# A change to a kernel

A Trainium2 kernel in raw Bass. Each change is traced through the code before it is run; then its result is given, and at the end why.

## The inputs

The reference program's inputs, by name, type and shape:

~~~text
x: float32 [64, 32, 512]
ctx_1024: float32 [64, 257, 512]
L0_xattn_W_out: float32 [512, 512]
L0_xattn_b_out: float32 [512]
L0_attn_Wd_q_w: float32 [512, 256]
L0_attn_Wd_q_b: float32 [256]
L0_attn_Wu_q_w: float32 [256, 512]
L0_attn_Wu_q_b: float32 [512]
L0_attn_Wq_r_w: float32 [256, 512]
L0_attn_Wq_r_b: float32 [512]
L0_attn_Wk_r_w: float32 [512, 512]
L0_attn_Wk_r_b: float32 [512]
L0_attn_Wd_kv_w: float32 [512, 256]
L0_attn_Wd_kv_b: float32 [256]
L0_attn_Wu_k_w: float32 [256, 512]
L0_attn_Wu_k_b: float32 [512]
L0_attn_Wu_v_w: float32 [256, 512]
L0_attn_Wu_v_b: float32 [512]
L0_attn_Wo_w: float32 [512, 512]
L0_attn_Wo_b: float32 [512]
L0_ffn_Wg: float32 [512, 8]
L0_ffn_bg: float32 [8]
L0_ffn_W1: float32 [8, 512, 512]
L0_ffn_b1: float32 [8, 512]
L0_ffn_W2: float32 [8, 512, 512]
L0_ffn_b2: float32 [8, 512]
~~~

## The kernel

This version passes the check below. Parts that the changes do not touch are left out, as marked.

~~~python
from contextlib import ExitStack
import numpy as np
import concourse.bass as bass
from concourse import mybir
F32, F32R, BF16 = mybir.dt.float32, mybir.dt.float32r, mybir.dt.bfloat16
I32, U32 = mybir.dt.int32, mybir.dt.uint32
ALU, ACT, AX = mybir.AluOpType, mybir.ActivationFunctionType, mybir.AxisListType
P = 128
B, S, D = 64, 32, 512
J = 257
H, HD = 16, 32
G, HL = D // P, P // HD
BT = P // S
T = B * S // P
C2 = (J - 1) // P
DQ = 256
E, FI = 8, 512
SLOTS = T + E - 1
SW = 24
EARLY = 2
BIG = 4096
EPS = 1e-5
XSCALE = float(HD) ** -0.5
# ... lines 24 to 41 left out
def angles():
    pos = (np.arange(P) % S).astype(np.float32)[:, None]
    ids = np.arange(D // 2, dtype=np.float32)
# ... lines 45 to 65 left out
IN_ROW_AT = 90112
def constant_table():
# ... lines 68 to 71 left out
    parts = {
        "ident": np.eye(P),
        "ones": np.ones((P, E)),
        "iota": np.tile(np.arange(P), (P, 1)),
# ... lines 76 to 78 left out
        "latent": (p[:, None] % S == np.arange(S)[None, :]),
        "ofbatch": (p[:, None] // S == np.arange(BT)[None, :]),
        "rope": np.tile(rope, (1, 2)),
        "before": (p[:, None] < p[None, :]),
        "all": np.ones((P, P)),
# ... lines 84 to 90 left out
class Until:
    def __init__(self, engine):
        self.engine, self.passed = engine, {}
    def wait_ge(self, signal, value):
        if value > self.passed.get(signal.name, 0):
            self.passed[signal.name] = value
            self.engine.wait_ge(signal, value)
class Own:
    def __init__(self, results):
        self.results, self.count = results, 0
    def done(self, instruction):
        instruction.then_inc(self.results, 1)
        self.count += 1
        return self.count
def tile_at(step, offset, later=(0, 0)):
    for t in (T - 2, T - 1):
        if step == TILE * (t + 1) + offset + later[t - T + 2]:
            return t
    t, rest = divmod(step - offset, TILE)
    return t - 1 if rest == 0 and 1 <= t <= T - 2 else -1
def part_at(step, offset, parts, later=(0, 0)):
    for part in range(parts):
        t = tile_at(step, offset + part, later)
# ... lines 114 to 118 left out
def program(nc, ins, out, const_at, x2_dram, norm3_dram):
    ctx = ExitStack()
    attention, crossing = ExitStack(), ExitStack()
    def signal(name):
        return ctx.enter_context(nc.semaphore(name))
    def sb(name, shape, dt=F32, stack=ctx):
        return stack.enter_context(nc.sbuf_tensor(name, shape, dt))
    def sba(name, shape, dt=F32):
        return sb(name, shape, dt, attention)
    far_end = nc.sbuf_top
    def sbx(name, shape, dt=F32):
        return crossing.enter_context(nc.sbuf_tensor(name, shape, dt, side="right"))
    kept_columns = const_at["minushalf"][1]
    consts = sb("consts", [P, kept_columns])
    running = sb("running", [P, E])
# ... lines 134 to 140 stand in the diff
        a, b = const_at[name]
        return consts[:, a:b] if b <= kept_columns else consts_1[:, a - kept_columns:b - kept_columns]
    ident, latent, rope = const("ident"), const("latent"), const("rope")
    samehead = sba("samehead", [P, G, HL, HD])
    last_t = sba("last_t", [P, G, B])
# ... lines 146 to 161 left out
    k_block = sba("k_block", [P, G, BT, HL, S])
    soft_block = sba("soft_block", [P, H, BT, S])
# ... lines 164 to 178 left out
    logits, top = sba("logits", [P, E]), sba("top", [P, 8])
    top_at, expert = sba("top_at", [P, 8], U32), sba("expert", [P, 1])
    context = [sbx(f"context{i}", [P, C2, D]) for i in range(4)]
    k_t = [sbx(f"k_t{i}", [P, 2, J]) for i in range(2)]
# ... lines 183 to 188 stand in the diff
    rot_bias = sba("rot_bias", [P, 2, 2, ROPE])
    rot_q, rot_k = sba("rot_q", [P, 2, 2, ROPE]), sba("rot_k", [P, G, 2, ROPE])
    down = [x_pair, late[:, 4:6, :]]
    staged_c, staged_d = sbx("staged_c", [P, G, D]), late[:, 0:4, :]
# ... lines 193 to 199 left out
    psum = [ctx.enter_context(nc.psum_tensor(f"bank{i}", [P, 512], F32)) for i in range(4)]
    att_bank, banks = psum[0], psum[1:4]
# ... lines 202 to 209 left out
    def rows16(t_):
        return t_[:, :].rearrange("p (n j) -> p n j", j=S)
    def per_row(s_):
        return s_[:, :].unsqueeze(2).broadcast_to([P, H, S])
# ... lines 214 to 235 left out
        signal(n) for n in ("inverted", "plast_placed", "inv_placed", "spread_done", "inv_spread", "spread_used", "att_added", "att_used"))
# ... lines 237 to 244 left out
        signal(n) for n in ("self_scored", "soft_shifted", "soft_exped", "soft_summed", "soft_scaled", "soft_turned", "soft_placed"))
# ... lines 246 to 248 left out
    norm3_turned, x3_moved, gate_done, gate_used, chosen_made, rank_done, rank_used = (
        signal(n) for n in ("norm3_turned", "x3_moved", "gate_done", "gate_used", "chosen_made", "rank_done", "rank_used"))
    unit_done, weight_hi, weight_lo = signal("unit_done"), signal("weight_hi"), signal("weight_lo")
    down_moved, k_summed, bias_moved = signal("down_moved"), signal("k_summed"), signal("bias_moved")
    columns_made, SUM_Q, ROT_Q, ROT_K, ROT_B = signal("columns_made"), 1, 4, 7, 10
# ... lines 254 to 260 stand in the diff
            return weight_lo, CUTS.index((kind, c)) + 1
        return {"down": down_moved, "k": k_summed, "bias": bias_moved}[kind], c + 1
    bank_of = {"queries": 0, "spread": 0, "xout": 0, "norm": 1, "qkv0": 1, "qkv2": 1, "out": 2, "inv": 1, "gate": 0, "av": 0, "qkv1": 2, "q": 1, "k": 0, "norm3": 1, "rank": 0, "qkv3": 0, "self": 1}
    step_of = {"queries": QUERIES, "spread": SPREAD, "inv": SPREAD_INV, "xout": XOUT, "norm": TURN1, "qkv0": QKV, "qkv1": QKV + 4, "qkv2": QKV + 8, "qkv3": QKV + 12,
               "q": TURN_Q, "k": TURN_K, "self": SELF, "av": AV, "out": OUT, "norm3": TURN3, "gate": GATE, "rank": RANK}
    later_of = {"out": LATER["OUT"], "norm3": LATER["TURN3"], "gate": LATER["GATE"], "rank": LATER["RANK"]}
    def stage_step(stage, t):
        return step_of[stage] + TILE * (t + 1) + (later_of.get(stage, (0, 0))[t - T + 2] if t >= T - 2 else 0)
    emptied = {"queries": queries_placed, "spread": spread_used, "inv": att_used, "xout": x1_made, "norm": norm_lo, "q": q2_moved, "self": soft_shifted, "av": self_lo,
               "out": x2_made, "norm3": x3_moved, "gate": gate_used, "rank": rank_used}
    last_bank = banks[(bank_of["queries"] + 1) % 3]
    units_of_bank = [[n for n, at in enumerate(UNIT_AT) if n % 3 == bank_of["queries"] and (at > TILE + TILE + QUERIES) == after] for after in (False, True)]
    def attended_self(t):
        if t == T - 1:
            return scores[:, :, 0:P].rearrange("p b (g i) -> p g b i", g=G)
        return grid4(banks[bank_of["av"]])
# ... lines 277 to 280 left out
    def bank_before(stage, t):
        uses = [(stage_step(s, u), s, u) for s in bank_of for u in range(max(t - 5, 0), min(t + 6, T))
                if bank_of[s] == bank_of[stage] and stage_step(s, u) < stage_step(stage, t)]
        return max(uses)[1:] if uses else None
    x_rows = ins["x"].rearrange("b s d -> (b s) d").rearrange("(t p) d -> t p d", p=P)
    def sync_program():
        sp, until = nc.sync, Until(nc.sync)
# ... lines 288 to 307 left out
        sp.dma_start(consts[:, :], ins["const"][:, 0:kept_columns]).then_inc(const_loaded, 16)
        load_keys(0)
        sp.dma_start(last_rows[0:B, :], ins["ctx_1024"][:, J - 1, :]).then_inc(last_loaded, 16)
# ... lines 311 to 322 left out
        sp.dma_start(consts_1[:, :], ins["const"][:, a:b]).then_inc(tables_loaded, 16)
        a, b = const_at["before"][0], const_at["samehead"][1]
        sp.dma_start(tables[:, 0:b - a], ins["const"][:, a:b]).then_inc(tables_loaded, 16)
        for step in range(LAST_STEP):
# ... lines 327 to 353 left out
            if step == STEPS * (B + 1):
                until.wait_ge(attended, 2 * B)
                until.wait_ge(plast_kept, 2 * B)
                until.wait_ge(scored, 2 * B)
                until.wait_ge(k_last_moved, 2 * B)
                for e in range(EARLY):
                    load_expert(sp, e)
    def tensor_program():
        pe, until = nc.tensor, Until(nc.tensor)
# ... lines 363 to 469 left out
        def stages(step):
# ... lines 471 to 535 left out
            if t >= 0:
# ... lines 537 to 542 left out
                if t == T - 1:
                    for pair in range(2):
                        until.wait_ge(prob_moved[pair], B)
# ... lines 546 to 579 left out
            if t >= 0:
# ... lines 581 to 583 left out
                pe.matmul(bank[:, E:2 * E], before_and_all[:, 1, :], chosen_one[:, :], start=True, stop=True).then_inc(rank_done, 1)
# ... lines 585 to 608 left out
    def scalar_program():
        act, until = nc.scalar, Until(nc.scalar)
        def broadcast(dst, name):
            src = ins[name]
            act.dma_start(dst, src.unsqueeze(0).broadcast_to([P, src.shape[0]])).then_inc(small_loaded, 16)
        def place_queries(t):
            until.wait_ge(queries_turned, t + 1)
            until.wait_ge(scored, 2 * BT * t)
            act.activation(q_t[:, :, :, :].rearrange("p g b i -> p (g b i)"), banks[bank_of["queries"]][:, :], ACT.Copy,
                           scale=XSCALE).then_inc(queries_placed, 1)
        def cut(dst, src):
            act.activation(dst, src, ACT.Copy).then_inc(weight_hi, 1)
        def scale(x, dst, n, done):
            act.activation(dst, x, ACT.Identity, bias=shift[n][:, :], scale=rstd[n][:, :]).then_inc(done, 1)
# ... lines 623 to 638 left out
        def move_prob(b, pair):
            until.wait_ge(prob_turned, 2 * b + pair + 1)
            until.wait_ge(attended, 2 * b - 1 + pair)
            act.activation(prob_t[pair][:, :, :, :].rearrange("p g c n -> p (g c n)"), scores[:, 2 * pair, :], ACT.Copy).then_inc(prob_moved[pair], 1)
# ... lines 643 to 652 left out
        def stages(step):
# ... lines 654 to 657 left out
            if t >= 0:
                until.wait_ge(att_used, t + 1)
                until.wait_ge(xout_done, t)
                act.activation(op_hi[OP_ATT][:, :, :], split3(att_w), ACT.Copy).then_inc(att_hi, 1)
            t = tile_at(step, SCALE1)
            if t >= 0:
# ... lines 664 to 667 left out
                scale(x_tile[t % 4][:, :], norm_w[:, :], "s", normed_s)
            t = tile_at(step, TURN1)
            if t >= 0:
                until.wait_ge(norm_turned, t + 1)
                until.wait_ge(qkv_done, 4 * t)
                act.activation(op_hi[OP_NORM][:, :, :], split3(banks[bank_of["norm"]]), ACT.Copy).then_inc(norm_hi, 1)
            t = tile_at(step, TURN_Q + 1)
            if t >= 0:
                until.wait_ge(q_turned, t + 1)
                until.wait_ge(self_scored, t)
                act.activation(q2_t[:, :], banks[bank_of["q"]][:, :], ACT.Copy, scale=SSCALE).then_inc(q2_moved, 1)
            t = tile_at(step, TURN_K + 1)
            if t >= 0:
# ... lines 681 to 683 left out
                for hl in (1, 3):
                    rows = slice(hl * HD, (hl + 1) * HD)
                    src = banks[bank_of["k"]][rows, :].rearrange("p (g b j) -> p g b j", g=G, b=BT)
                    done = act.activation(k_block[rows, :, :, hl, :], src, ACT.Copy)
# ... lines 688 to 693 left out
            if 0 <= t < T - 1:
# ... lines 695 to 697 left out
                rows = slice(bl * S, (bl + 1) * S)
                act.activation(soft_block[rows, :, bl, :], soft_t[rows, :].rearrange("p (h i) -> p h i", h=H), ACT.Copy).then_inc(soft_placed, 1)
            t = tile_at(step, AV + 1)
            if t >= 0:
                until.wait_ge(av_done, t + 1)
                until.wait_ge(out_done, t)
                act.activation(by_batch(op_hi[OP_SELF]), attended_self(t), ACT.Copy).then_inc(self_hi, 1)
            t = tile_at(step, SCALE3, LATER["SCALE3"])
            if t >= 0:
# ... lines 707 to 711 left out
                scale(x_tile[t % 4][:, :], norm3[:, :], "r", normed_r)
            t = tile_at(step, TURN3 + 1, LATER["TURN3"])
            if t >= 0:
                until.wait_ge(norm3_turned, t + 1)
                until.wait_ge(gate_done, t)
# ... lines 717 to 722 stand in the diff
                              allow_slow_non_contiguous=True).then_inc(low_loaded, 16)
        def load_small():
            broadcast(bias_xout[:, :], "L0_xattn_b_out")
            broadcast(bias_g[:, :], "L0_ffn_bg")
# ... lines 727 to 734 left out
        scale(by_head(x_tile[0][:, :]), by_group(norm_x[:, :]), "x", normed_x)
        place_queries(0)
        until.wait_ge(last_turned, 1)
        act.activation(last_t[:, :, :].rearrange("p g b -> p (g b)"), last_bank[:, 0:G * B], ACT.Copy).then_inc(last_ready, 1)
        for step in range(LAST_STEP):
            b, k = divmod(step, STEPS)
            if k == MAX_AT[0] and b < B:
# ... lines 742 to 747 left out
            if k == MAX_AT[1] and b < B:
                exp(b, 2)
                exp(b, 3)
            if k == TURN_P_AT[0] and b < B and 0 not in DVE_PROB:
                move_prob(b, 0)
            if k == TURN_P_AT[1] and b < B and 1 not in DVE_PROB:
                move_prob(b, 1)
            t = b // BT
            if step % TILE == SCALE_X and t + 1 < T:
                until.wait_ge(rstd_x, t + 2)
                until.wait_ge(queries_turned, t + 1)
                scale(by_head(x_tile[(t + 1) % 4][:, :]), by_group(norm_x[:, :]), "x", normed_x)
# ... lines 760 to 768 left out
    def vector_program():
        dve, until, own = nc.vector, Until(nc.vector), dve_results
        def measure(x, n, done):
            a = own.done(dve.bn_stats(stats[n][:, :], x))
            until.wait_ge(dve_own, a)
            dve.bn_aggr(mean_var[n][:, :], stats[n][:, :]).then_inc(done, 1)
        def cut(kind, c, dst, src, high):
            until.wait_ge(weight_hi, CUTS.index((kind, c)) + 1)
            dve.tensor_tensor(dst, src, high.bitcast(F32), ALU.subtract).then_inc(weight_lo, 1)
        def set_up(n):
# ... lines 779 to 788 left out
            if kind == "rot":
                columns = slice(E_AT, E_AT + 2 * ROPE)
                cut(kind, 0, w_lo["qkv"][:, :, columns], bank[:, 0:G * 2 * ROPE].rearrange("p (k n) -> p k n", k=G), w_hi["qkv"][:, :, columns])
            if kind == "k":
# ... lines 793 to 795 left out
                dve.tensor_tensor(staged_d[:, c, :], staged_d[:, c, :], bank[:, :], ALU.add).then_inc(k_summed, 1)
            if kind == "bias":
                until.wait_ge(unit_done, n + 1)
                until.wait_ge(columns_made, ROT_B)
                if c == 0:
                    dve.tensor_tensor(bias_qk[:, 0, :], bias_qk[:, 0, :], bank[:, :], ALU.add).then_inc(bias_moved, 1)
                if c == 1:
                    dve.tensor_tensor(rot_bias[:, 0, :, :], rot_bias[:, 0, :, :],
                                      bank[:, 0:2 * ROPE].rearrange("p (a c) -> p a c", a=2), ALU.add).then_inc(bias_moved, 1)
                if c == 2:
                    dve.tensor_tensor(bias_qk[:, 1, :], bias_qk[:, 1, :], bank[:, :], ALU.add).then_inc(bias_moved, 1)
                if c == 3:
                    dve.tensor_tensor(bias_v[:, :], bias_v[:, :], bank[:, :], ALU.add).then_inc(bias_moved, 1)
        def cut_k(c):
            cut("k", c, w_lo["qkv"][:, c, K_AT:K_AT + D], staged_d[:, c, :], w_hi["qkv"][:, c, K_AT:K_AT + D])
        def end_biases():
            until.wait_ge(bias_moved, 4)
            until.wait_ge(small_loaded, 16 * SMALL)
            a = own.done(dve.tensor_tensor(rot_bias[:, :, :, :], rot_bias[:, :, :, :], rope_of(rope), ALU.mult))
            b = own.done(dve.tensor_tensor(bias_qk[:, 0, :], bias_qk[:, 0, :], row_uq[:, :], ALU.add))
            c = own.done(dve.tensor_tensor(bias_qk[:, 1, :], bias_qk[:, 1, :], row_uk[:, :], ALU.add))
            until.wait_ge(dve_own, a)
            a = own.done(dve.tensor_tensor(turned_part[:, :, :], rot_bias[:, :, 0, :], rot_bias[:, :, 1, :], ALU.add))
            until.wait_ge(dve_own, a)
            dve.tensor_tensor(bias_qk[:, :, 0:ROPE], bias_qk[:, :, 0:ROPE], turned_part[:, :, :], ALU.add).then_inc(bias_made, 1)
# ... lines 821 to 833 left out
        def largest(b, pair):
            until.wait_ge(scored, 2 * b + pair + 1)
            until.wait_ge(exped, 4 * (b - 2) + 2 * pair + 2)
            dve.tensor_reduce(negmax[b % 2][:, 2 * pair:2 * pair + 2], scores[:, 2 * pair:2 * pair + 2, 0:J], AX.X, ALU.max, negate=True).then_inc(maxed, 1)
        def cut_low(op, src, hi_cut, value, lo_cut):
            until.wait_ge(hi_cut, value)
            dve.tensor_tensor(op_lo[op][:, :, :], src, op_hi[op][:, :, :].bitcast(F32), ALU.subtract).then_inc(lo_cut, 1)
        def place_ranks(ts):
            until.wait_ge(dve_own, own.count)
# ... lines 843 to 857 stand in the diff
                until.wait_ge(exped, 4 * BT * (t + 1))
                until.wait_ge(inv_placed, t)
                dve.reciprocal(inv[:, :, :].rearrange("p g b -> p (g b)"), sums[t % 2][:, :, :].rearrange("p g b -> p (g b)")).then_inc(inverted, 1)
            t = tile_at(step, ATT)
            if t >= 0:
# ... lines 863 to 866 left out
                last = last_t[:, :, BT * t:BT * t + BT].unsqueeze(3).broadcast_to([P, G, BT, S])
                dve.tensor_tensor(grid4(att_w), grid4(banks[bank_of["spread"]]), last, ALU.mult).then_inc(spread_used, 1)
                until.wait_ge(attended, 2 * (BT * t + BT))
                until.wait_ge(spread_used, t + 1)
                dve.tensor_tensor(att_w[:, :], att_w[:, :], att_bank[:, :], ALU.add).then_inc(att_added, 1)
            t = tile_at(step, ATT_INV)
            if t >= 0:
                until.wait_ge(inv_spread, t + 1)
                until.wait_ge(att_added, t + 1)
                dve.tensor_tensor(att_w[:, :], att_w[:, :], banks[bank_of["inv"]][:, :], ALU.mult).then_inc(att_used, 1)
            t = tile_at(step, X1)
            if t >= 0:
                until.wait_ge(xout_done, t + 1)
                until.wait_ge(x_biased, t + 1)
                dve.tensor_tensor(x_tile[t % 4][:, :], x_tile[t % 4][:, :], banks[bank_of["xout"]][:, :], ALU.add).then_inc(x1_made, 1)
# ... lines 882 to 884 left out
            if t >= 0:
                until.wait_ge(qkv_done, 4 * t)
                cut_low(OP_NORM, split3(banks[bank_of["norm"]]), norm_hi, t + 1, norm_lo)
            t = tile_at(step, QKV + 4)
            if t >= 0:
# ... lines 890 to 894 left out
                dve.tensor_tensor(qk[:, 0, 0:QW], banks[bank_of["qkv0"]][:, 0:QW], bias_qk[:, 0, 0:QW], ALU.add).then_inc(qkv_moved, 1)
            t = tile_at(step, QKV + 8)
            if t >= 0:
                bank = banks[bank_of["qkv1"]]
# ... lines 899 to 901 left out
                dve.tensor_tensor(rotated[:, :, :, :], rope_of(bank[:, E_AT - QW:E_AT + ROT - QW]), rope_of(rope), ALU.mult).then_inc(rotation_made, 1)
                dve.tensor_tensor(qk[:, 0, QW:D], bank[:, 0:D - QW], bias_qk[:, 0, QW:D], ALU.add)
                n = 2 * QW - K_AT
                dve.tensor_tensor(qk[:, 1, 0:n], bank[:, K_AT - QW:QW], bias_qk[:, 1, 0:n], ALU.add).then_inc(qkv_moved, 1)
            t = tile_at(step, QKV + 12)
            if t >= 0:
                bank = banks[bank_of["qkv2"]]
# ... lines 909 to 911 left out
                dve.tensor_tensor(qk[:, 1, n:D], bank[:, 0:m], bias_qk[:, 1, n:D], ALU.add)
                dve.tensor_tensor(v_w[t % 2][:, 0:QW - m], bank[:, m:QW], bias_v[:, 0:QW - m], ALU.add).then_inc(qkv_moved, 1)
            t = tile_at(step, QKV + 16)
            if t >= 0:
                until.wait_ge(qkv_done, 4 * t + 4)
                n = 3 * QW - V_AT
                dve.tensor_tensor(v_w[t % 2][:, n:D], banks[bank_of["qkv3"]][:, 0:QW], bias_v[:, n:D], ALU.add).then_inc(qkv_moved, 1)
# ... lines 919 to 929 left out
            if t >= 0:
                bank = banks[bank_of["self"]]
# ... lines 932 to 934 left out
                a = own.done(dve.tensor_reduce(smax[:, :], rows16(bank), AX.X, ALU.max))
                until.wait_ge(dve_own, a)
                dve.tensor_tensor(rows16(soft), rows16(bank), per_row(smax), ALU.subtract).then_inc(soft_shifted, 1)
            t = tile_at(step, SOFT_SUM)
            if t >= 0:
                until.wait_ge(soft_exped, t + 1)
                until.wait_ge(soft_scaled, t)
                a = own.done(dve.tensor_reduce(ssum[:, :], rows16(soft), AX.X, ALU.add))
                until.wait_ge(dve_own, a)
                if t < T - 1:
                    dve.reciprocal(ssum[:, :], ssum[:, :]).then_inc(soft_summed, 1)
                else:
                    a = own.done(dve.reciprocal(ssum[:, :], ssum[:, :]))
                    until.wait_ge(dve_own, a)
                    dve.tensor_tensor(rows16(soft), rows16(soft), per_row(ssum), ALU.mult).then_inc(soft_scaled, 1)
# ... lines 950 to 955 left out
            if t >= 0:
                until.wait_ge(self_hi, t + 1)
                dve.tensor_tensor(by_batch(op_lo[OP_SELF]), attended_self(t), by_batch(op_hi[OP_SELF]).bitcast(F32), ALU.subtract).then_inc(self_lo, 1)
            t = tile_at(step, X2, LATER["X2"])
            if t >= 0:
                until.wait_ge(out_done, t + 1)
                until.wait_ge(x1_biased, t + 1)
                dve.tensor_tensor(x_tile[t % 4][:, :], x_tile[t % 4][:, :], banks[bank_of["out"]][:, :], ALU.add).then_inc(x2_made, 1)
# ... lines 964 to 967 left out
            if t >= 0:
                until.wait_ge(gate_done, t + 1)
                until.wait_ge(small_loaded, 16 * SMALL)
                until.wait_ge(dve_own, own.count)
                dve.tensor_tensor(logits[:, :], banks[bank_of["gate"]][:, 0:E], bias_g[:, :], ALU.add).then_inc(gate_used, 1)
                until.wait_ge(gate_used, t + 1)
                a = own.done(dve.max(top[:, :], logits[:, :]))
                until.wait_ge(dve_own, a)
                a = own.done(dve.max_index(top_at[:, :], top[:, :], logits[:, :]))
                until.wait_ge(dve_own, a)
                a = own.done(dve.tensor_copy(expert[:, :], top_at[:, 0:1]))
                until.wait_ge(dve_own, a)
                until.wait_ge(rank_done, t)
# ... lines 981 to 987 stand in the diff
                until.wait_ge(dve_own, own.count)
                a = own.done(dve.tensor_tensor(logits[:, :], bank[:, 0:E], running[:, :], ALU.add))
                until.wait_ge(dve_own, a)
                b = own.done(dve.tensor_tensor(logits[:, :], logits[:, :], onehot[:, t, :], ALU.mult))
                dve.tensor_tensor(running[:, :], bank[:, E:2 * E], running[:, :], ALU.add).then_inc(rank_used, 1)
# ... lines 993 to 1001 stand in the diff
        turn_keys(0, 1)
        for step in range(LAST_STEP):
            b, k = divmod(step, STEPS)
            t, bl = divmod(b, BT)
            if k == MAX_AT[0] and b < B:
                largest(b, 0)
            if k == KEYS_AT[0] and b + 1 < B:
                turn_keys(b + 1, 0)
            if k == MAX_AT[1] and b < B:
                largest(b, 1)
            if k == TURN_P_AT[0] and b < B and 0 in DVE_PROB:
                move_prob(b, 0)
            if k == KEYS_AT[1] and b + 1 < B:
                turn_keys(b + 1, 1)
            if k == TURN_P_AT[1] and b < B and 1 in DVE_PROB:
# ... lines 1017 to 1021 left out
            if step == TABLES_AT:
# ... lines 1023 to 1030 left out
                dve.tensor_copy(low_wide, low_bias[:, :].unsqueeze(2).broadcast_to([P, G, P])).then_inc(tables_made, 1)
# ... lines 1032 to 1035 left out
            if step == ROT_K_AT:
                columns = slice(E_AT + 2 * ROPE, E_AT + ROT)
# ... lines 1038 to 1044 left out
    def pool_program():
        pool, until, own = nc.gpsimd, Until(nc.gpsimd), pool_results
        def root(n, measured, value, normed, done):
# ... lines 1048 to 1050 left out
            a = own.done(pool.tensor_scalar(rstd[n][:, :], mean_var[n][:, 1:2], EPS, None, ALU.add))
            until.wait_ge(pool_own, a)
            a = own.done(pool.tensor_tensor(rstd[n][:, :], rstd[n][:, :], const("minushalf"), ALU.pow))
            until.wait_ge(pool_own, a)
            pool.tensor_scalar(shift[n][:, :], rstd[n][:, :], mean_var[n][:, 0:1], -1.0, ALU.mult, ALU.mult).then_inc(done, 1)
# ... lines 1056 to 1068 left out
        def stages(step):
            lat = latent.unsqueeze(1).unsqueeze(1).broadcast_to([P, G, BT, S])
            t = tile_at(step, PLACE_LAST)
            if t >= 0:
# ... lines 1073 to 1076 left out
                pool.tensor_tensor(op_plast[:, :, :, :], plast[t % 2][:, :, :].unsqueeze(3).broadcast_to([P, G, BT, S]), lat,
                                   ALU.mult).then_inc(plast_placed, 1)
            t = tile_at(step, PLACE_INV)
            if t >= 0:
                until.wait_ge(inverted, t + 1)
                until.wait_ge(inv_spread, t)
                pool.tensor_tensor(op_inv[:, :, :, :], inv[:, :, :].unsqueeze(3).broadcast_to([P, G, BT, S]), lat, ALU.mult).then_inc(inv_placed, 1)
            t = tile_at(step, ATT_LO)
            if t >= 0:
                until.wait_ge(att_hi, t + 1)
                until.wait_ge(xout_done, t)
                pool.tensor_tensor(op_lo[OP_ATT][:, :, :], split3(att_w), op_hi[OP_ATT][:, :, :].bitcast(F32), ALU.subtract).then_inc(att_lo, 1)
            t = tile_at(step, X_BIAS)
            if t >= 0:
                until.wait_ge(small_loaded, 16 * SMALL)
                until.wait_ge(normed_x, t + 1)
                pool.tensor_tensor(x_tile[t % 4][:, :], x_tile[t % 4][:, :], bias_xout[:, :], ALU.add).then_inc(x_biased, 1)
# ... lines 1094 to 1097 left out
            if t >= 0:
                until.wait_ge(rotation_made, t + 1)
                a = own.done(pool.tensor_tensor(turned_part[:, :, :], rotated[:, :, 0, :], rotated[:, :, 1, :], ALU.add))
                until.wait_ge(pool_own, a)
                until.wait_ge(qkv_moved, 4 * t + 2)
                pool.tensor_tensor(qk[:, :, 0:ROPE], qk[:, :, 0:ROPE], turned_part[:, :, :], ALU.add).then_inc(qk_made, 1)
            t = tile_at(step, OUT_BIAS)
            if t >= 0:
                until.wait_ge(normed_s, t + 1)
                pool.tensor_tensor(x_tile[t % 4][:, :], x_tile[t % 4][:, :], bias_out[:, :], ALU.add).then_inc(x1_biased, 1)
            t = tile_at(step, SOFT_SCALE)
            if 0 <= t < T - 1:
                until.wait_ge(soft_summed, t + 1)
                pool.tensor_tensor(rows16(soft), rows16(soft), per_row(ssum), ALU.mult).then_inc(soft_scaled, 1)
# ... lines 1112 to 1114 left out
        pool.memset(running[:, :], 0.0).then_inc(zeroed, 1)
# ... lines 1116 to 1118 left out
        for step in range(LAST_STEP):
            b, k = divmod(step, STEPS)
            t, bl = divmod(b, BT)
            if k == KEEP_AT[0] and b < B:
                keep_last(b, 0)
                if b + 1 < B:
                    move_last(b + 1, 0)
            if k == KEEP_AT[1] and b < B:
                keep_last(b, 1)
                if b + 1 < B:
# ... lines 1129 to 1131 left out
            if step == SUM_AT:
                until.wait_ge(staged_c_loaded, 32)
                pool.tensor_tensor(staged_c[:, 0:2, :], staged_c[:, 0:2, :], staged_c[:, 2:4, :], ALU.add).then_inc(columns_made, 1)
# ... lines 1135 to 1146 left out
            stages(step)
    SLAB = 2 * G * FI
    w_all_at = far_end - E * SLAB * 4
    w_all = []
# ... lines 1151 to 1159 stand in the diff
    w_all.append(nc.alloc_sbuf_tensor_at("w_all", [P, E, 2, G, FI], F32, offset=w_all_at))
    sync_program()
# ... lines 1162 to 1169 stand in the diff
    b2 = [sb(f"b2_{i}", [P, D]) for i in range(2)]
    b1 = [sb(f"b1_{i}", [P, G]) for i in range(2)]
    w1 = [sb(f"w1_{i}", [P, FI]) for i in range(2 * G)]
    NR = 6
    LEAD = NR - 2
    rows = [sb(f"rows{i}", [P, D]) for i in range(NR)]
    NN = 4
    normed3 = [sb(f"normed3_{i}", [P, D]) for i in range(NN)]
    rows_t = [sb(f"rows_t{i}", [P, G, P]) for i in range(2)]
    hidden = [sb(f"hidden{i}", [P, G, P]) for i in range(2)]
    routing = ExitStack()
# ... lines 1181 to 1196 stand in the diff
    normed_gathered = [signal(f"normed_gathered{i}") for i in range(NN)]
    first_done, gelu_done, second_done = (signal(n) for n in ("first_done", "gelu_done", "second_done"))
    shifted, summed = signal("shifted"), signal("summed")
    out_rows = out.rearrange("b s d -> (b s) d")
    w_of = w_all[0]
    def attention_over(until):
        until.wait_ge(rank_done, T)
        until.wait_ge(x3_moved, T)
        until.wait_ge(dve_own, ranked)
# ... lines 1206 to 1209 left out
    def expert_sync_program():
        sp, until = nc.sync, Until(nc.sync)
# ... lines 1212 to 1214 left out
        def load_bias(s):
            until.wait_ge(shifted, s - 1)
            at = sp.value_load(of_slot_i[0:1, s:s + 1], min_val=0, max_val=E - 1)
            src = ins["L0_ffn_b2"][bass.ds(at, 1), :].unsqueeze(0).broadcast_to([P, 1, D])
            sp.dma_start(b2[s % 2][:, :].unsqueeze(1), src).then_inc(b2_loaded[s % 2], 16)
        load_expert(sp, EARLY)
        until.wait_ge(rows_gathered[0], 16)
        until.wait_ge(known, EXPERTS)
# ... lines 1223 to 1227 left out
                until.wait_ge(x_moved_e, s + 1)
                load_expert(sp, EARLY + 2 + s)
            if s + 2 < SLOTS:
                load_bias(s + 2)
# ... lines 1232 to 1242 stand in the diff
            until.wait_ge(normed_gathered[s % NN], 16 * (s // NN + 1))
            until.wait_ge(x_moved_e, s - 1)
            for g in range(G):
                done = pe.transpose(bank[:, g * P:(g + 1) * P], normed3[s % NN][:, g * P:(g + 1) * P], ident)
            done.then_inc(turned_e, 1)
        turn_rows(0)
        for s in range(SLOTS):
# ... lines 1250 to 1263 left out
            bank = banks[s % 2]
            until.wait_ge(summed, s - 1)
            if s == 0:
                until.wait_ge(known, PUT_AT)
            loaded_to(until, s)
            until.wait_ge(known, EXPERTS)
# ... lines 1270 to 1275 left out
    def expert_scalar_program():
        act, until = nc.scalar, Until(nc.scalar)
        attention_over(until)
        act.activation(unread[:, :], running[:, 0:1], ACT.Gelu)
        place = {}
        def copy_first(s):
            until.wait_ge(known, EXPERTS)
# ... lines 1283 to 1285 left out
            for k in range(2):
                act.activation(w1[(s % 2) * G + k][:, :], w_of[:, bass.ds(place[s], 1), :, :, :][:, 0, 0, k, :],
                               ACT.Copy).then_inc(w1_copied, 1)
        def move_rows(s):
# ... lines 1290 to 1292 left out
            act.activation(rows_t[s % 2][:, :, :].rearrange("p g n -> p (g n)"), bank[:, :], ACT.Copy).then_inc(x_moved_e, 1)
# ... lines 1294 to 1307 left out
    def expert_vector_program():
        dve, until, own = nc.vector, Until(nc.vector), dve_results
        attention_over(until)
# ... lines 1311 to 1335 stand in the diff
        then(dve.tensor_reduce(of_slot[:, :], past[:, :, 0:E - 1], AX.X, ALU.add))
        then(dve.tensor_scalar(place_of[:, :], of_slot[:, :], -1.0, float(E - 1), ALU.mult, ALU.add))
        dve.tensor_copy(of_slot_i[:, :], of_slot[:, :]).then_inc(known, 1)
        dve.tensor_copy(at_i[:, :], place_of[:, :]).then_inc(known, 1)
        def copy_first(s):
            until.wait_ge(known, EXPERTS)
# ... lines 1342 to 1350 left out
        for s in range(SLOTS):
# ... lines 1352 to 1355 left out
            dve.tensor_tensor(rows[s % NR][:, :], rows[s % NR][:, :], banks[s % 2][:, :], ALU.add).then_inc(summed, 1)
    def expert_pool_program():
        pool, until, own = nc.gpsimd, Until(nc.gpsimd), pool_results
        attention_over(until)
# ... lines 1360 to 1368 stand in the diff
            pool.indirect_dma_start(rows[s % NR][:, :], None, x2_dram[:, :],
                                    bass.IndirectOffsetOnAxis(ap=take_at[:, s:s + 1], axis=0)).then_inc(rows_gathered[s % NR], 16)
        def gather_normed(s):
            until.wait_ge(turned_e, s - NN + 1)
            pool.indirect_dma_start(normed3[s % NN][:, :], None, norm3_dram[:, :],
                                    bass.IndirectOffsetOnAxis(ap=take_at[:, s:s + 1], axis=0)).then_inc(normed_gathered[s % NN], 16)
        def add_bias(s):
            until.wait_ge(b2_loaded[s % 2], 16 * (s // 2 + 1))
            until.wait_ge(rows_gathered[s % NR], 16 * (s // NR + 1))
            pool.tensor_tensor(rows[s % NR][:, :], rows[s % NR][:, :], b2[s % 2][:, :], ALU.add).then_inc(shifted, 1)
        def scatter(s):
            until.wait_ge(summed, s + 1)
            until.wait_ge(known, PUT_AT)
            pool.indirect_dma_start(out_rows, bass.IndirectOffsetOnAxis(ap=put_at[:, s:s + 1], axis=0), rows[s % NR][:, :], None,
                                    bounds_check=B * S - 1, oob_is_err=False).then_inc(rows_scattered[s % NR], 16)
# ... lines 1384 to 1401 left out
    ranked = dve_results.count
# ... lines 1403 to 1413 left out
def kernel(**inputs):
# ... lines 1415 to 1421 left out
    out = nc.dram_tensor("out_0", (B, S, D), F32, kind="ExternalOutput").ap()
# ... lines 1423 to 1426 left out
~~~

## The check

Each version is built for the chip and then run in the instruction-level simulator with its race detector on. The run must end, and the outputs must be finite and agree with the reference within bounds. A version can fail by a data race, a semaphore race, a deadlock, NaN or inf, wrong values, a read of memory that it has not written, or a refusal by the build. The simulator fills memory that was never written with NaN and refuses most reads of bytes that still belong to an earlier tile.

## Change 1, to the kernel above

~~~diff
--- before.py
+++ after.py
@@ -134,7 +134,9 @@
     onehot = sb("onehot", [P, T, E])
     rank = sb("rank", [P, T])
     rank_i, rank_row_i, rank_tile_i = (sb(n, [P, T], I32) for n in ("rank_i", "rank_row_i", "rank_tile_i"))
-    slot_row, slot_tile = sb("slot_row", [P, T]), rank
+    slot_tile = rank
+    count_i = sb("count_i", [P, E], I32)
+    starts, ends = sb("starts", [P, E]), sb("ends", [P, E])
     b1_all = sb("b1_all", [P, E, G])
     consts_1 = sba("consts_1", [P, const_at["rope"][1] - kept_columns])
     def const(name):
@@ -183,6 +185,7 @@
     prob = [sbx(f"prob{i}", [P, 2, J]) for i in range(2)]
     prob_t = [sbx(f"prob_t{i}", [P, 2, C2, P]) for i in range(2)]
     in_row = nc.alloc_sbuf_tensor_at("in_row", [P, T, P], BF16, offset=IN_ROW_AT)
+    row_in_row = nc.alloc_sbuf_tensor_at("row_in_row", [P, T, P], BF16, offset=IN_ROW_AT - 2 * T * P)
     q_t = sbx("q_t", [P, G, BT, S])
     keys = [sbx(f"keys{i}", [P, C2, P // HD, G, HD]) for i in range(2)]
     low_bias = sba("low_bias", [P, G])
@@ -254,7 +257,7 @@
     tables_made, bias_made, zeroed = signal("tables_made"), signal("bias_made"), signal("zeroed")
     dve_own, pool_own = signal("dve_own"), signal("pool_own")
     dve_results, pool_results = Own(dve_own), Own(pool_own)
-    in_row_made = signal("in_row_made")
+    in_row_made, row_in_row_made = signal("in_row_made"), signal("row_in_row_made")
     def emptied_unit(n):
         kind, c = UNITS[n]
         if kind in ("xout", "q", "v", "rot"):
@@ -717,6 +720,9 @@
                 if t == 0:
                     until.wait_ge(unit_done, len(UNITS))
                 act.activation(x3[:, :], banks[bank_of["norm3"]][:, :], ACT.Copy).then_inc(x3_moved, 1)
+                if t == T - 1:
+                    until.wait_ge(in_row_made, 1)
+                    act.activation(row_in_row[:, 0:T - 1, :], in_row[:, 0:T - 1, :], ACT.Copy, scale=const("row")).then_inc(row_in_row_made, 1)
         def load_low():
             for i, name in enumerate(("L0_attn_Wd_q_b", "L0_attn_Wd_kv_b")):
                 act.dma_start(low_bias[:, 2 * i:2 * i + 2], ins[name].rearrange("(c p) -> p c", p=P),
@@ -843,15 +849,11 @@
             a = own.done(dve.tensor_copy(rank_i[:, ts], rank[:, ts]))
             until.wait_ge(dve_own, a)
             a = own.done(dve.tensor_scalar(rank_row_i[:, ts], rank_i[:, ts], P - 1, None, ALU.bitwise_and))
-            b = own.done(dve.tensor_scalar(rank_tile_i[:, ts], rank_i[:, ts], 7, None, ALU.arith_shift_right))
-            until.wait_ge(dve_own, a)
-            a = own.done(dve.tensor_copy(slot_row[:, ts], rank_row_i[:, ts]))
-            until.wait_ge(dve_own, b)
-            own.done(dve.tensor_copy(slot_tile[:, ts], rank_tile_i[:, ts]))
+            own.done(dve.tensor_scalar(rank_tile_i[:, ts], rank_i[:, ts], 7, None, ALU.arith_shift_right))
             until.wait_ge(dve_own, a)
             n = ts.stop - ts.start
             dve.tensor_tensor(in_row[:, ts, :], const("iota").unsqueeze(1).broadcast_to([P, n, P]),
-                              slot_row[:, ts].unsqueeze(2).broadcast_to([P, n, P]), ALU.is_equal).then_inc(in_row_made, 1)
+                              rank_row_i[:, ts].unsqueeze(2).broadcast_to([P, n, P]), ALU.is_equal).then_inc(in_row_made, 1)
         def stages(step):
             t = tile_at(step, INVERT)
             if t >= 0:
@@ -981,7 +983,7 @@
                 dve.tensor_scalar(chosen_one[:, :], const("iota")[:, 0:E], expert[:, :], None, ALU.is_equal).then_inc(chosen_made, 1)
                 own.done(dve.tensor_scalar(onehot[:, t, :], const("iota")[:, 0:E], expert[:, :], None, ALU.is_equal))
             t = tile_at(step, RANK + 1, LATER["RANK"])
-            if t >= 0:
+            if 0 <= t < T - 1:
                 bank = banks[bank_of["rank"]]
                 until.wait_ge(rank_done, t + 1)
                 until.wait_ge(zeroed, 1)
@@ -993,9 +995,9 @@
                 until.wait_ge(dve_own, b)
                 until.wait_ge(rank_used, t + 1)
                 own.done(dve.tensor_reduce(rank[:, t:t + 1], logits[:, :], AX.X, ALU.add))
-                if t >= T - 2:
+                if t == T - 2:
                     until.wait_ge(qkv_done, 4 * T)
-                    place_ranks(slice(0, T - 1) if t == T - 2 else slice(T - 1, T))
+                    place_ranks(slice(0, T - 1))
         until.wait_ge(x_loaded[0], 16)
         measure(x_tile[0][:, :], "x", measured_x)
         turn_keys(0, 0)
@@ -1151,9 +1153,39 @@
     def load_expert(sp, e):
         sp.dma_start(w_all[0][:, E - 1 - e, 0, :, :], ins["L0_ffn_W1"][e].rearrange("(k p) n -> p k n", p=P)).then_inc(expert_loaded[e], 16)
         sp.dma_start(w_all[0][:, E - 1 - e, 1, :, :], ins["L0_ffn_W2"][e].rearrange("(k p) n -> p k n", p=P)).then_inc(expert_loaded[e], 16)
+    def last_ranks():
+        dve, until, own = nc.vector, Until(nc.vector), dve_results
+        bank = banks[bank_of["rank"]]
+        until.wait_ge(rank_done, T)
+        until.wait_ge(dve_own, own.count)
+        total = own.done(dve.tensor_tensor(starts[:, :], bank[:, E:2 * E], running[:, :], ALU.add))
+        placed = own.done(dve.tensor_tensor(logits[:, :], bank[:, 0:E], running[:, :], ALU.add))
+        until.wait_ge(dve_own, total)
+        padded = own.done(dve.tensor_scalar(count_i[:, :], starts[:, :], 1.0, float(P - 1), ALU.max, ALU.add))
+        until.wait_ge(dve_own, placed)
+        own_place = own.done(dve.tensor_tensor(logits[:, :], logits[:, :], onehot[:, T - 1, :], ALU.mult))
+        until.wait_ge(dve_own, padded)
+        counted = own.done(dve.tensor_scalar(count_i[:, :], count_i[:, :], 7, None, ALU.arith_shift_right))
+        until.wait_ge(dve_own, own_place)
+        ranked = own.done(dve.tensor_reduce(rank[:, T - 1:T], logits[:, :], AX.X, ALU.add))
+        until.wait_ge(dve_own, counted)
+        ended = own.done(dve.tensor_tensor_scan(ends[:, :], const("ones"), count_i[:, :], 0.0, ALU.mult, ALU.add))
+        until.wait_ge(dve_own, ranked)
+        whole = own.done(dve.tensor_copy(rank_i[:, T - 1:T], rank[:, T - 1:T]))
+        until.wait_ge(dve_own, ended)
+        own.done(dve.tensor_tensor(starts[:, :], ends[:, :], count_i[:, :], ALU.subtract))
+        until.wait_ge(dve_own, whole)
+        row = own.done(dve.tensor_scalar(rank_row_i[:, T - 1:T], rank_i[:, T - 1:T], P - 1, None, ALU.bitwise_and))
+        own.done(dve.tensor_scalar(rank_tile_i[:, T - 1:T], rank_i[:, T - 1:T], 7, None, ALU.arith_shift_right))
+        until.wait_ge(dve_own, row)
+        dve.tensor_tensor(in_row[:, T - 1, :], const("iota"), rank_row_i[:, T - 1:T].broadcast_to([P, P]), ALU.is_equal).then_inc(in_row_made, 1)
+        until.wait_ge(in_row_made, 2)
+        dve.tensor_scalar(row_in_row[:, T - 1, :], in_row[:, T - 1, :], const("row"), None, ALU.mult).then_inc(row_in_row_made, 1)
+        until.wait_ge(dve_own, own.count)
     tensor_program()
     scalar_program()
     vector_program()
+    last_ranks()
     pool_program()
     crossing.close()
     crossing.enter_context(nc.sbuf_tensor("early_experts", [P, EARLY * SLAB], F32, side="right"))
@@ -1162,8 +1194,7 @@
     attention.close()
     crossing.close()
     crossing.enter_context(nc.sbuf_tensor("experts", [P, E * SLAB], F32, side="right"))
-    count_i = sb("count_i", [P, E], I32)
-    starts, ends, of_slot = sb("starts", [P, E]), sb("ends", [P, E]), sb("of_slot", [P, SW])
+    of_slot = sb("of_slot", [P, SW])
     of_slot_i, at_i = sb("of_slot_i", [P, SW], I32), sb("at_i", [P, SW], I32)
     unread = sb("unread", [P, 1])
     put_at, take_at = sb("put_at", [P, SW], U32), sb("take_at", [P, SW], U32)
@@ -1181,16 +1212,15 @@
     def sbr(name, shape, dt=F32):
         return sb(name, shape, dt, routing)
     chosen, start_tile = sbr("chosen", [P, T, E]), sbr("start_tile", [P, T])
-    in_tile = sbr("in_tile", [P, T, SW])
-    tile_and_row = sbr("tile_and_row", [P, T, 2, SW], BF16)
+    in_tile, tile_in_tile = (sbr(n, [P, T, SW], BF16) for n in ("in_tile", "tile_in_tile"))
     past = sbr("past", [P, SW, E])
     place_of = sbr("place_of", [P, SW])
-    ids_tile, ids, ids_near = sbr("ids_tile", [P, SW]), sbr("ids", [P, SW]), sbr("ids_near", [P, SW])
+    ids_row, ids = sbr("ids_row", [P, SW]), sbr("ids", [P, SW])
     routing.close()
     b2_loaded = [signal(f"b2_loaded{i}") for i in range(2)]
     rows_gathered = [signal(f"rows_gathered{i}") for i in range(NR)]
     rows_scattered = [signal(f"rows_scattered{i}") for i in range(NR)]
-    in_tile_made, ids_made, slots_summed = (signal(n) for n in ("in_tile_made", "ids_made", "slots_summed"))
+    in_tile_made, ids_made, rows_summed, slots_summed = (signal(n) for n in ("in_tile_made", "ids_made", "rows_summed", "slots_summed"))
     known, TAKE_AT, PUT_AT, EXPERTS = signal("known"), 1, 2, 4
     w1_copied, w1_copied_dve = signal("w1_copied"), signal("w1_copied_dve")
     turned_e, x_moved_e = signal("turned_e"), signal("x_moved_e")
@@ -1232,11 +1262,15 @@
     def expert_tensor_program():
         pe, until = nc.tensor, Until(nc.tensor)
         attention_over(until)
-        until.wait_ge(ids_made, 2)
+        until.wait_ge(in_tile_made, 1)
+        for t in range(T):
+            until.wait_ge(row_in_row_made, t // (T - 1) + 1)
+            done = pe.matmul(banks[1][:, 0:SW], row_in_row[:, t, :], in_tile[:, t, :], start=(t == 0), stop=(t == T - 1))
+        done.then_inc(rows_summed, 1)
+        until.wait_ge(ids_made, 1)
         for t in range(T):
             until.wait_ge(in_row_made, t // (T - 1) + 1)
-            done = pe.matmul(banks[0][:, 0:2 * SW], in_row[:, t, :], tile_and_row[:, t, :, :].rearrange("p a s -> p (a s)"),
-                             start=(t == 0), stop=(t == T - 1))
+            done = pe.matmul(banks[0][:, 0:SW], in_row[:, t, :], tile_in_tile[:, t, :], start=(t == 0), stop=(t == T - 1))
         done.then_inc(slots_summed, 1)
         def turn_rows(s):
             bank = (scores[:, 2, :], att_bank)[s % 2]
@@ -1311,25 +1345,20 @@
         place = {}
         def then(instruction):
             until.wait_ge(dve_own, own.done(instruction))
-        then(dve.tensor_scalar(count_i[:, :], running[:, :], 1.0, float(P - 1), ALU.max, ALU.add))
-        then(dve.tensor_scalar(count_i[:, :], count_i[:, :], 7, None, ALU.arith_shift_right))
-        then(dve.tensor_copy(starts[:, :], count_i[:, :]))
-        then(dve.tensor_tensor_scan(ends[:, :], const("ones"), starts[:, :], 0.0, ALU.mult, ALU.add))
-        then(dve.tensor_tensor(starts[:, :], ends[:, :], starts[:, :], ALU.subtract))
         a = own.done(dve.tensor_tensor(chosen[:, :, :], onehot[:, :, :], starts[:, :].unsqueeze(1).broadcast_to([P, T, E]), ALU.mult))
         until.wait_ge(dve_own, a)
         then(dve.tensor_reduce(start_tile[:, :], chosen[:, :, :], AX.X, ALU.add))
-        then(dve.tensor_tensor(slot_tile[:, :], slot_tile[:, :], start_tile[:, :], ALU.add))
+        then(dve.tensor_tensor(slot_tile[:, :], rank_tile_i[:, :], start_tile[:, :], ALU.add))
         dve.tensor_tensor(in_tile[:, :, :], const("iota")[:, 0:SW].unsqueeze(1).broadcast_to([P, T, SW]),
                           slot_tile[:, :].unsqueeze(2).broadcast_to([P, T, SW]), ALU.is_equal).then_inc(in_tile_made, 1)
         until.wait_ge(in_tile_made, 1)
-        dve.tensor_tensor(tile_and_row[:, :, 0, :], in_tile[:, :, :],
+        dve.tensor_tensor(tile_in_tile[:, :, :], in_tile[:, :, :],
                           const("tile").unsqueeze(2).broadcast_to([P, T, SW]), ALU.mult).then_inc(ids_made, 1)
+        until.wait_ge(rows_summed, 1)
+        then(dve.tensor_scalar(ids_row[:, :], banks[1][:, 0:SW], float(BIG), None, ALU.add))
         until.wait_ge(slots_summed, 1)
-        then(dve.tensor_scalar(ids_tile[:, :], banks[0][:, 0:SW], float(P), float(BIG), ALU.mult, ALU.add))
-        then(dve.tensor_tensor(ids[:, :], ids_tile[:, :], banks[0][:, SW:2 * SW], ALU.add))
-        then(dve.tensor_scalar(ids_near[:, :], ids[:, :], float(B * S - 1), None, ALU.min))
-        dve.tensor_copy(take_at[:, :], ids_near[:, :]).then_inc(known, 1)
+        then(dve.scalar_tensor_tensor(ids[:, :], banks[0][:, 0:SW], float(P), ids_row[:, :], ALU.mult, ALU.add))
+        dve.tensor_scalar(take_at[:, :], ids[:, :], float(B * S - 1), None, ALU.min).then_inc(known, 1)
         dve.tensor_copy(put_at[:, :], ids[:, :]).then_inc(known, 1)
         then(dve.tensor_tensor(past[:, :, 0:E - 1], const("iota")[:, 0:SW].unsqueeze(2).broadcast_to([P, SW, E - 1]),
                                ends[:, 0:E - 1].unsqueeze(1).broadcast_to([P, SW, E - 1]), ALU.is_ge))
@@ -1360,9 +1389,6 @@
         for i in range(4):
             until.wait_ge(x2_stored[i], 16 * (T // 4))
         until.wait_ge(norm3_stored, 16 * T)
-        until.wait_ge(in_tile_made, 1)
-        pool.tensor_tensor(tile_and_row[:, :, 1, :], in_tile[:, :, :],
-                           const("row").unsqueeze(2).broadcast_to([P, T, SW]), ALU.mult).then_inc(ids_made, 1)
         until.wait_ge(known, TAKE_AT)
         def gather(s):
             until.wait_ge(rows_scattered[s % NR], 16 * (s // NR))
~~~

### Trace

1. Inventory, in diff order.
 - Allocation: `slot_row` goes; `slot_tile` is `rank`; `count_i`, `starts`, `ends` ([P,8], 32 bytes each) are allocated earlier, ahead of the attention tensors.
 - `row_in_row` [P,16,128] BF16 is placed at 90112 - 4096 = 86016.
 - New semaphore `row_in_row_made`.
 - ScalarE, at TURN3+1 of tile T-1: waits `in_row_made` 1, writes `row_in_row[:, 0:T-1, :]`, increments `row_in_row_made`.
 - `place_ranks`: two copies removed; `in_row` now compares with `rank_row_i`.
 - RANK+1 on VectorE skips t = 15; `place_ranks` runs only for t = 14.
 - New `last_ranks()` on VectorE: bank 0, `starts`, `count_i`, `ends`, `logits`, `rank`, `in_row` row 15, `row_in_row` row 15; increments `in_row_made` and `row_in_row_made`.
 - Routing: `in_tile`, `tile_in_tile` BF16; `rows_summed` added.
 - TensorE: one 16-matmul group into bank 1, another into bank 0.
 - VectorE expert setup shortened; Pool product removed.

2. Constants: T = 64*32/128 = 16, SW = 24. `in_row` spans 90112 to 94208 and `row_in_row` 86016 to 90112, so they adjoin without overlap. Does a later expert load destroy `row_in_row` before TensorE reads it? The weights lie in slabs of 16384 bytes under `far_end`. If `w_all_at` were 81920, both tables would lie in index 0, expert 7. That load is `EARLY + 2 + s` with s = 3, behind `until.wait_ge(known, EXPERTS)`. `known` reaches 4 after VectorE read both PSUM sums. Closed on that placement. What attention tensor occupies those bytes earlier lies in omitted lines; the ScalarE write follows `in_row_made` 1, itself behind `qkv_done` 4T, and `norm3_turned` 16.

3. Can ScalarE deadlock on `until.wait_ge(in_row_made, 1)`? Its `x3_moved` increment for tile 15 is issued before the wait. VectorE's increment comes from RANK+1 of tile 14, whose rank matmul needs nothing ScalarE issues after that wait in the printed lines. Gate of tile 15 needs `x3_moved` 16, already issued. No cycle shows.

4. `place_ranks(slice(0, 15))`: `a` is the count of the `rank_row_i` write; the wait on `a` stands before the `in_row` comparison. `rank_tile_i` has the next count and is read only in the expert part, after `attention_over` waits `ranked`. I32 against F32 in `is_equal` converts to fp32; values up to 127 are exact. The removed `slot_tile` copy is replaced by `rank_tile_i` in the addition with `start_tile`. Closed.

5. `last_ranks` in order. `rank_done` 16, then `dve_own` at `own.count`, which covers `onehot[:, 15, :]` and the earlier `logits` readers. `starts` = bank columns 8..15 plus `running`, where `running` holds tiles 0..14 since `rank_used` 15 was awaited at tile 14. Each dependent line is preceded by a wait on its producer: `total` before `count_i`, `placed` before the product, `padded` before the shift, `counted` before the scan, `ended` before the subtraction, `whole` before the mask, `row` before `in_row`. The final `starts` write follows `padded`, the reader of the old value. `ends` and `starts` are covered by the last `own.count` wait. The program calls it before `ranked` is taken, so the counts agree.

6. Does the missing sixteenth `rank_used` strand a waiter? `emptied["rank"]` serves the next user of bank 0; rank of tile 15 is the last printed stage there. The expert group on bank 0 waits `ids_made`, which follows `last_ranks` on VectorE. Bank 1 held norm3, emptied under `x3_moved` 16. The two groups use different banks, so reading `banks[1]` during the bank 0 group is no collision. Closed.

7. Operands. `scale=const("row")` and the VectorE scalar need a [P,1] column; the table's shape for "row" is omitted, and the old `unsqueeze(2).broadcast_to` admits [P,1]. Rows 0..127 are exact in BF16. `scalar_tensor_tensor` takes one PSUM input, `banks[0]`, which the Trainium skill on PSUM allows. Arithmetic: tile sum times 128 plus (row sum + BIG), as before.

8. Who increments `row_in_row_made`? Two instructions on two engines: ScalarE's `row_in_row[:, 0:T-1, :]` ... `.then_inc(row_in_row_made, 1)`, and VectorE's `row_in_row[:, T-1, :]` ... `.then_inc(row_in_row_made, 1)`. The waiter is TensorE: `until.wait_ge(row_in_row_made, t // (T - 1) + 1)`. For t = 0, t // 15 + 1 = 1; for t = 7, 1; for t = 14, 1; for t = 15, 2. The design means 1 to stand for ScalarE's rows 0..14 and 2 for VectorE's row 15.

9. Must ScalarE's increment come first? VectorE waits only `in_row_made` 2 before its increment, which is its own signal. Its earlier wait `rank_done` 16 goes back through `chosen_made`, gate of tile 15 and `x3_moved` 16. That last signal is carried by `act.activation(x3[:, :], ...)`, issued before ScalarE's `row_in_row` activation. It says nothing about the completion of the later one. `in_row_made` 1 runs from VectorE to ScalarE, the opposite direction. So the increments are unordered, and VectorE's may make the value 1 alone.

10. Does another TensorE wait cover the gap? Before t = 0 TensorE passes `attention_over` (`rank_done`, `x3_moved`, `dve_own`) and `in_tile_made` 1. `in_tile_made` follows `last_ranks` on VectorE, so VectorE's increment is issued earlier on the same queue, and `until.wait_ge(dve_own, own.count)` does not involve ScalarE. At t = 0 the wait for 1 can therefore be met by VectorE's increment alone, and matmuls 0..14 would read rows ScalarE need not have written. Only at t = 15 does value 2 prove both. The lines omitted in `attention_over` are unchanged and older than this semaphore, so they cannot name it. The Trainium overview states that the engines run in parallel and synchronize only through semaphores; none here orders the two.

11. `in_row_made` for comparison: both increments come from VectorE, in queue order with a strict FIFO, so its value 1 means rows 0..14. `rows_summed`, `slots_summed` and `ids_made` have one incrementer each. `known` is incremented by VectorE only in the printed lines. Those close.

12. Weighing. In likely timing ScalarE finishes its 1920 elements per partition well before VectorE's long chain through gate, ranking and `last_ranks`, so values would probably be right, and a plain data race would show only if VectorE won. The gap itself stands on every schedule: a wait for 1 that VectorE's increment alone can meet. The forecast is a semaphore race on `row_in_row_made`; the residual doubt is an unseen ordering of ScalarE before VectorE in omitted lines.

Verdict before the run: it fails with a semaphore race (chance of passing: 10 in 100).

### Result

The version failed with a data race.

~~~text
RaceCondition: Single-core race (core 0)
READ(row_in_row_50) without proper synchronization with prior op WRITE(row_in_row_50) which is Activation instruction #607, but this READ is only synchronized with Activation instructions through #606.
Prior Instruction I-8448 : ACT Activation wait:S[in_row_made]>=1 out=[dt.bfloat16@row_in_row_50_set:[[2048, 128], [1, 1920]]] in=[dt.bfloat16@in_row_49_set:[[2048, 128], [1, 1920]], 0, dt.float32@consts_set+280:[[282, 128], [1, 1]], 0] func=ActivationFunctionType.Copy  update:S[row_in_row_made]++1
Current Instruction I-12357 :  PE Matmult wait:S[row_in_row_made]>=1 out=[dt.float32@bank2_set:[[512, 128], [1, 24]]] in=[dt.bfloat16@in_tile_set:[[384, 128], [1, 24]], dt.bfloat16@row_in_row_50_set:[[2048, 128], [1, 128]]] start_tensor_calc=True stop_tensor_calc=False tile_size=(128, 128) tile_position=(0, 0) 
~~~

## Trying a fix

Step 10 found it: Activation #607 (I-8448) writes rows 0..14, and I-12357 waits only `row_in_row_made` >= 1, which VectorE's increment can meet. TensorE must wait for both increments before row 0. Every other printed signal of the change has one incrementing engine.

~~~diff
--- before.py
+++ after.py
@@ -1265,5 +1265,5 @@
         until.wait_ge(in_tile_made, 1)
         for t in range(T):
-            until.wait_ge(row_in_row_made, t // (T - 1) + 1)
+            until.wait_ge(row_in_row_made, 2)
             done = pe.matmul(banks[1][:, 0:SW], row_in_row[:, t, :], in_tile[:, t, :], start=(t == 0), stop=(t == T - 1))
         done.then_inc(rows_summed, 1)
~~~

The signal gets exactly two increments, so a wait for 2 counts both, in either order, before the first matmul reads. TensorE already needed 2 at t = 15, so no new dependency or deadlock arises, and no space is added. The later product still starts after `ids_made`. The remaining risk is a second fault behind this matmul, such as reuse of the routing bytes or a bank in omitted lines; the printed waits close those that can be traced. Chance of passing: 88 in 100.

The patched version passed the check.

The run confirms that the check passes once both increments are awaited before t = 0; the patched version was not run on a chip. It cures the fault. "TensorE must wait for both increments before row 0" is too strong: separate semaphores, or VectorE waiting for ScalarE's increment before its own, would also order the read. The staged wait for row 15 is given up, though `in_tile_made` already stood behind that row in VectorE's queue.

## Why change 1 failed

On a semaphore that two engines increment once each, a wait for 1 proves a given producer only if the other's increment is ordered after that producer's or after the wait. The full count proves both. Before the change TensorE waited `ids_made` 2, the full count of VectorE's and Pool's increments, and its partial waits on `in_row_made` had VectorE as the one incrementer.

A chip is exposed too: the Trainium skill's overview says engines run in parallel and synchronize only through semaphores, so a late ScalarE would leave stale rows under the matmuls. Not run on a chip.

The trace in hindsight. Steps 8 to 10 reached the right lines; what went wrong is in step 12: "a plain data race would show only if VectorE won". It tied the report of a memory race to which engine finishes first. The message argues from synchronization instead: the read is "only synchronized with Activation instructions through #606".

Step 10 had already written the deciding fact, that matmuls 0 to 14 "would read rows ScalarE need not have written". That describes a data race, two accesses that nothing orders. The partial wait itself is already met by VectorE's increment, which stands behind `in_tile_made` 1 that TensorE has passed, so it proves nothing of ScalarE's write.

No second fault showed. The patched version leaves what steps 2 to 7 closed untouched, and it passed. Step 7's [P,1] reading of `const("row")` is confirmed by the operand `[1, 1]` in the message.

To carry over. When a change lets two engines increment one semaphore and a consumer waits for a partial count, check that every increment the wait does not mean to count is ordered after the wait or after those it does count. If one is not, and nothing else orders the producer before the read, the read of its buffer behind that wait is itself an unordered access, and a data race may be what is reported.
